# A change to a kernel

A Trainium2 kernel in raw Bass for eight cores. Each change is traced through the code before it is run; then its result is given, and at the end why.

## The inputs

The reference program's inputs, by name, type and shape, before any split over the cores:

~~~text
x: float32 [32, 100, 256]
ctx_1024: float32 [32, 361, 256]
mask_BxS2_if1: int32 [32, 361]
g_xattn: float32 [2]
g_ffn: float32 [2]
L0_xattn_Wq: float32 [256, 256]
L0_xattn_bq: float32 [256]
L0_xattn_Wk: float32 [256, 256]
L0_xattn_bk: float32 [256]
L0_xattn_Wv: float32 [256, 256]
L0_xattn_bv: float32 [256]
L0_xattn_Wo: float32 [256, 256]
L0_xattn_bo: float32 [256]
L0_ffn_w_gate: float32 [768, 256]
L0_ffn_w_up: float32 [768, 256]
L0_ffn_w_down: float32 [256, 768]
L1_xattn_wq: float32 [256, 256]
L1_xattn_wk: float32 [256, 256]
L1_xattn_wv: float32 [256, 256]
L1_xattn_wo: float32 [256, 256]
L1_xattn_rel_bias: float32 [32, 16]
L1_ffn_weight: float32 [256, 256]
~~~

## The kernel

This version passes the check below. Parts that the changes do not touch are left out, as marked.

~~~python
from contextlib import ExitStack, contextmanager
import concourse.bass as bass
from concourse import mybir
F32 = mybir.dt.float32
BF16 = mybir.dt.bfloat16
F32R = mybir.dt.float32r
I32 = mybir.dt.int32
I16 = mybir.dt.int16
U16 = mybir.dt.uint16
ALU = mybir.AluOpType
ACT = mybir.ActivationFunctionType
AX_X = mybir.AxisListType.X
RMAX = bass.bass_isa.ReduceOp.max
CORES = 8
B, T, D = 32, 100, 256
OWN = B // CORES
S = 361
H, DK = 16, 16
DV = DK + 1
C = D // 128
FF = 768
FC = FF // 128
BL = 32
G = 4
NG = B // G
GT = G * T
KC = 121
NKC = 3
# ... lines 29 to 34 left out
HALF = 8
LINE = NKC * KC + T - 1
@contextmanager
def semaphores(nc, prefix):
    taken = []
    def sem(name):
        taken.append(nc.alloc_semaphore(name=prefix + name))
        return taken[-1]
# ... lines 43 to 45 left out
def wait_from_one(eng, semaphore, value):
    if value > 0:
        eng.wait_ge(semaphore, value)
def split_product(nc, out, left, right, chunks):
    terms = [(c, a, b) for c in range(chunks) for a, b in ((0, 0), (0, 1), (1, 0))]
    for n, (c, a, b) in enumerate(terms):
        last = nc.tensor.matmul(out, left[a](c), right[b](c), start=(n == 0), stop=(n == len(terms) - 1))
    return last
# ... lines 54 to 57 left out
def load_stack(eng, tile, parts, order, t, loaded):
    row = 0
    for first, n in order:
        eng.dma_start(tile[row * DK:(row + n) * DK, :, :].rearrange("r h n -> r (h n)"),
                      parts[t, first:first + n, :, :].rearrange("p (d h) n -> (p d) (h n)", h=H)).then_inc(loaded, 16)
# ... lines 63 to 65 left out
def stage_setup0(nc, ap, dram, keep, x_first, c_first):
    with ExitStack() as ctx:
        sb = lambda n, s, d=F32: ctx.enter_context(nc.sbuf_tensor(n, s, d))
        sem = ctx.enter_context(semaphores(nc, "s_"))
        causal = sb("causal_f", [T + 1, 2, T])
# ... lines 71 to 77 stand in the diff
            (keep["ident"][:, :], ap["ident"]), (causal[:, :, :], ap["causal"]), (io[:, :], ap["ones_ident"]),
            (keep["mask"][:, :], ap["mask"]),
            (gate_in[:, 0:2], ap["g_xattn"].rearrange("(a n) -> a n", a=1).to_broadcast([128, 2])),
            (gate_in[:, 2:4], ap["g_ffn"].rearrange("(a n) -> a n", a=1).to_broadcast([128, 2])),
            (keep["select"][STACK:STACK + 2 * HALF, :], ap["select"]),
            (keep["bq"][:, :], ap["bq"]),
# ... lines 84 to 90 stand in the diff
        with nc.Block() as block:
            @block.sync
            def _(sp):
# ... lines 94 to 97 left out
            def _(pe):
# ... lines 99 to 101 left out
            def _(act):
                act.dma_start(onehot[:, :], ap["onehot"]).then_inc(line_loaded, 16)
                for dst, src in loads[1::2]:
                    act.dma_start(dst, src).then_inc(loaded, 16)
# ... lines 106 to 111 stand in the diff
                dve.wait_ge(loaded, 16 * len(loads))
# ... lines 113 to 121 stand in the diff
            @block.gpsimd
            def _(pool):
                nc.gpsimd.memset(keep["neg_half"][:, :], -0.5).then_inc(built, 1)
                nc.gpsimd.memset(keep["absmax"][:, :], 0.0).then_inc(built, 1)
# ... lines 126 to 135 left out
def weight_scales(dve, w4, n, ready):
    WMAX, STEPS = 7.0, 3
    name = w4["names"][n]
    scale, inv = w4["scale"][name][:, :], w4["inv"][name][:, :]
    blocks = w4["q"][name][:, :].rearrange("p (b i) -> p b i", i=BL)
    dve.tensor_reduce(scale, blocks, AX_X, ALU.max, apply_absolute_value=True).then_inc(ready, 1)
# ... lines 142 to 145 left out
def quantise_weights(pool, w4, k, scaled, chain):
# ... lines 147 to 155 left out
    if step == 0:
        done = pool.tensor_tensor(blocks, blocks, wide(w4["inv"]), ALU.mult)
    elif step == 1:
        done = pool.tensor_scalar(q, q, ROUND, ROUND, ALU.add, ALU.subtract)
    elif step == 2:
        done = pool.tensor_scalar(q, q, -WMAX - 1.0, WMAX, ALU.max, ALU.min)
# ... lines 162 to 170 stand in the diff
    w_names = w4["names"]
    w_blocks = {n: [(r, c) for c in range(C) for r in range(FC)] if n != "w_down" else
                [(c, r) for r in range(FC) for c in range(C)] for n in w_names}
    w_jobs = [(n, s, w_blocks[n][s:s + 4]) for n in w_names for s in range(0, C * FC, 4)]
    W_FIRST = PIECES * NG
    OWN_FIRST = W_FIRST + len(w_jobs)
# ... lines 177 to 179 left out
    BY_ACT = lambda j: W_FIRST <= j < OWN_FIRST or j < W_FIRST and j % PIECES in (X0, X1)
    TAIL = S - 2 * KC
    with ExitStack() as ctx:
        sb = lambda n, s, d=F32: ctx.enter_context(nc.sbuf_tensor("b_" + n, s, d))
        ps = lambda n, s: ctx.enter_context(nc.psum_tensor("b_" + n, s, F32))
        sem = ctx.enter_context(semaphores(nc, "b_"))
# ... lines 186 to 205 stand in the diff
        top = SC[:, 0, 4 * T:4 * T + HALF]
        ST = [ps(f"ST{n}", [128, 512]) for n in range(3)]
        PJ = ps("PJ", [128, 512])
        OP, M_ = ps("O", [128, 512]), ps("M", [128, 512])
        x_loaded = [sem(f"x_loaded{u}") for u in range(XSLOTS)]
        c_loaded, k_stored, q_stored, ks_loaded, qs_loaded = [[sem(f"{n}{u}") for u in range(2)] for n in (
            "c_loaded", "k_stored", "q_stored", "ks_loaded", "qs_loaded")]
        pad_loaded, stored = [[sem(f"{n}{u}") for u in range(SLOTS)] for n in ("pad_loaded", "stored")]
        (piece_mm, hi_ready, rest_ready, mid_ready, lo_ready, v_ready, turned, stats0, aggr0, var_eps0, rstd0_ready, xn0_ready,
         w_loaded, ones) = [sem(n) for n in (
             "piece_mm", "hi", "rest", "mid", "lo", "v", "turned", "stats0", "aggr0", "var_eps0", "rstd0", "xn0", "w_loaded",
             "ones")]
        (zeroed, pads_built, selected, s_mm, top_ready, high_ready, minus_ready, m_mm, m_ready, st_mm, p_ready, pv_mm,
         o_ready, oT_mm, rsum_ready, on_ready, onT_mm, onT_ready, y_mm, xb_ready, x1_ready, stats, aggr, var_eps,
         rstd_ready, xn_ready, xnT_mm, xnT_ready, absmax) = [sem(n) for n in (
             "zeroed", "pads_built", "selected", "s_mm", "top", "high", "minus", "m_mm", "m", "st_mm", "p", "pv_mm",
             "o", "oT_mm", "rsum", "on", "onT_mm", "onT", "y_mm", "xb", "x1", "stats", "aggr", "var_eps",
             "rstd", "xn", "xnT_mm", "xnT", "absmax")]
# ... lines 224 to 229 stand in the diff
        def w_done(t):
            return sum(3 if n % G > 1 else 1 for n in range(W_START, t))
        def bank(j):
            return ([PJ] + ST)[j % 4] if j < AHEAD else PJ
        def wait_emptied(eng, j):
# ... lines 235 to 241 stand in the diff
                if i in (OK0, OK1):
                    eng.wait_ge(rest_ready, 4 * NG + 2 * n + i - OK0 + 1)
                else:
                    eng.wait_ge(v_ready, 2 * NG + 2 * n + i - OV0 + 1)
            elif i in (V0, V1):
                eng.wait_ge(v_ready, 2 * g + i - V0 + 1)
            else:
                eng.wait_ge(rest_ready, 4 * g + {K0: 1, K1: 2, Q0: 3, Q1: 4}[i])
# ... lines 250 to 261 left out
        with nc.Block() as block:
            @block.sync
            def _(sp):
# ... lines 265 to 368 left out
                for u in range(SLOTS):
                    sp.wait_ge(stored[u], 16 * sum((2 if t < OWN else 1) for t in range(u, B - G, SLOTS)))
# ... lines 371 to 374 left out
                    sp.wait_ge(v1_stored[u], 16 * 2 * OWN // 2)
                sp.wait_ge(line_stored, 16)
# ... lines 377 to 386 stand in the diff
                    wait_emptied(pe, j - 4 if 4 <= j < AHEAD else max((n for n in range(j) if bank(n) is out), default=-1))
                    if j >= OWN_FIRST:
                        n, i = divmod(j - OWN_FIRST, OWN_PIECES)
                        if i == OK0:
                            pe.wait_ge(w1_loaded, 2 * 16)
                            pe.wait_ge(c_loaded[n % 2], 16 * C * ((NG + n + 1) // 2))
                        own = own_view(c[n % 2])
                        if i in (OK0, OK1):
                            for h in range(C):
                                last = nc.tensor.matmul(out[:, 0:S], wk1[:, h, (i - OK0) * 128:(i - OK0 + 1) * 128],
                                                        own[:, h, :], start=(h == 0), stop=(h == C - 1))
                        else:
                            for a in range(2 if i == OV0 else 1):
                                first = (2 * (i - OV0) + a) * KC
                                rows = min(KC, S - first)
                                for h in range(C):
                                    last = nc.tensor.matmul(out[0:rows, a * D:(a + 1) * D], own[:, h, first:first + rows],
                                                            wv1[:, h, :], start=(h == 0), stop=(h == C - 1))
                    elif j >= W_FIRST:
                        n, s, blocks = w_jobs[j - W_FIRST]
                        pe.wait_ge(w_chain, W_STEPS // len(w_names) * (w_names.index(n) + 1))
                        width = D if n != "w_down" else FF
                        for a, (r, cc) in enumerate(blocks):
                            last = transpose(nc, out[:, a * 128:(a + 1) * 128],
# ... lines 411 to 424 stand in the diff
                            last = transpose(nc, out[:, b * T:(b + 1) * T], xn0[:, b, (i - X0) * 128:(i - X0 + 1) * 128],
# ... lines 426 to 432 stand in the diff
                                     start=True, stop=False, skip_group_check=True)
                    for j in range(4):
                        last = nc.tensor.matmul(out[0:T, j * T:(j + 1) * T], left(heads + j), right(heads + j),
                                                start=False, stop=True, skip_group_check=True)
                    return last
                def batch(t):
                    return (t // G) % 2, slice(t % G * T, (t % G + 1) * T)
                def scores(t, h):
# ... lines 441 to 444 left out
                    if h == 0:
                        pe.wait_ge(pad_loaded[t % SLOTS], 2 * 16 * (t // SLOTS + 1))
                    wait_from_one(pe, top_ready, 2 * t + h)
                    for a in range(2):
                        last = masked(SC[:, a, :], keep["ones_ident"][:, :], pad_rhs[t % SLOTS], HALF * h + 4 * a,
# ... lines 450 to 458 left out
                def shifted(t, r):
# ... lines 460 to 463 left out
                    masked(ST[n % len(ST)], pad_lhs[t % SLOTS][:, :], keep["causal_rhs"], QUARTER * r,
                           lambda head: ks[u][:, head, cols], lambda head: qs[u][:, head, cols]).then_inc(st_mm, 1)
                def weighted_v(t, h):
                    pe.wait_ge(p_ready, 4 * t + 2 * h + 2)
                    if h == 0:
                        wait_from_one(pe, o_ready, t)
                        pe.wait_ge(v_ready, 2 * (t // G) + t % G // 2 + 1)
# ... lines 471 to 477 stand in the diff
                def turn_o(t):
                    pe.wait_ge(o_ready, t + 1)
                    wait_from_one(pe, x1_ready, t)
                    for g in range(4):
                        last = transpose(nc, M_[0:T, g * 128:(g + 1) * 128], o_sb[:, g * T:(g + 1) * T],
                                         keep["ident"][:, :])
                    last.then_inc(oT_mm, 1)
                def turn_rows(src, ready, t, first, done):
                    pe.wait_ge(ready, t + 1)
                    for cc in range(C):
                        last = transpose(nc, M_[:, first + cc * T:first + (cc + 1) * T], src[:, cc * 128:(cc + 1) * 128],
# ... lines 489 to 500 stand in the diff
                for j in range(AHEAD - 4, AHEAD):
                    wait_emptied(pe, j)
# ... lines 503 to 506 left out
                for t in range(B + 2):
                    main, ahead, tail, behind = t < B, t < B - 1, 0 < t <= B, t > 1
# ... lines 509 to 541 left out
            def _(act):
                def high(j, parts, m, bias, done_by):
# ... lines 544 to 551 left out
                def normalise(g):
                    act.wait_ge(rstd0_ready, g + 1)
                    wait_from_one(act, piece_mm, PIECES * (g - 1) + X1 + 1)
                    for b in range(G):
                        nc.scalar.activation(xn0[:, b, :], x[g % XSLOTS][:, b, :], ACT.Identity, bias=off0[:, b:b + 1],
                                             scale=rstd0[:, b:b + 1]).then_inc(xn0_ready, 1)
                def piece(j):
# ... lines 559 to 565 left out
                    if j >= OWN_FIRST:
                        n, i = divmod(j - OWN_FIRST, OWN_PIECES)
                        if i in (OK0, OK1):
                            act.wait_ge(piece_mm, j + 1)
# ... lines 570 to 573 left out
                            nc.scalar.copy(kp[n % 2][:, 0, i - OK0, 0:S], bank(j)[:, 0:S]).then_inc(hi_ready, 1)
                        elif i == OV0:
                            act.wait_ge(rest_ready, 4 * NG + 2 * n + 2)
                            nc.scalar.copy(kp[n % 2][:, 1, :, 0:S], krest[:, :, 0:S]).then_inc(mid_ready, 1)
                    elif j >= W_FIRST:
                        n, s, blocks = w_jobs[j - W_FIRST]
                        act.wait_ge(piece_mm, j + 1)
                        nc.scalar.copy(ffw[n][:, s * 128:(s + 4) * 128], bank(j)[:, :]).then_inc(turned, 1)
                    elif i in (K0, K1):
# ... lines 583 to 589 stand in the diff
                    act.wait_ge(m_mm, 2 * t + h + 1)
                    for b in range(2):
                        nc.scalar.copy(qs[t // G % 2][STACK:ROWS, HALF * h + 4 * b:HALF * h + 4 * b + 4,
                                                      t % G * T:(t % G + 1) * T],
                                       ST[(4 * t + 2 * h) % len(ST)][STACK:ROWS, 4 * T:5 * T]
                                       .rearrange("p (a n) -> p a n", a=1).to_broadcast([2 * HALF, 4, T])).then_inc(m_ready, 1)
                def exps(t, r):
                    n = 4 * t + r
                    act.wait_ge(st_mm, n + 1)
                    wait_from_one(act, pv_mm, 2 * (t - 1) + r // 2 + 1)
                    nc.scalar.activation(p[r][:, :, :].rearrange("p j n -> p (j n)"), ST[n % len(ST)][0:T, 0:4 * T],
                                         ACT.Exp).then_inc(p_ready, 1)
                def select(u, heads):
# ... lines 603 to 608 stand in the diff
                    piece(j)
                place_minus(0, 0)
                for t in range(B + 2):
                    main, ahead, tail, behind = t < B, t < B - 1, 0 < t <= B, t > 1
# ... lines 613 to 617 left out
                    if tail:
                        act.wait_ge(pv_mm, 2 * t)
                        nc.scalar.copy(o_sb[:, :], OP[:, 0:4 * T]).then_inc(o_ready, 1)
                    between(t, 1, piece)
                    if behind:
                        act.wait_ge(rstd_ready, t - 1)
                        wait_from_one(act, xnT_mm, t - 2)
                        nc.scalar.activation(xn[:, :], x1[(t - 2) % SLOTS][:, :], ACT.Identity, bias=off[:, 0:1],
                                             scale=rstd[:, 0:1]).then_inc(xn_ready, 1)
# ... lines 627 to 629 left out
                        exps(t, 2)
                        exps(t, 3)
# ... lines 632 to 638 stand in the diff
                        act.wait_ge(xnT_mm, t - 1)
                        wait_from_one(act, stored[v], 16 * sum((2 if n < OWN else 1) for n in range(v, t - 2, SLOTS)))
                        nc.scalar.copy(xnT[v][:, :, :], M_[:, C * T:2 * C * T].rearrange("p (c n) -> p c n", c=C))\
                            .then_inc(xnT_ready, 1)
                    between(t, 3, piece)
                    if t == B - 2:
                        act.wait_ge(turned, sum(BY_ACT(n) for n in range(NPIECES)))
                        nc.scalar.copy(w_gate[0][:, :], ffw["w_gate"][:, :]).then_inc(w_high, 1)
                    if t < 4:
                        heads = slice(4 * t, 4 * t + 4)
# ... lines 649 to 656 stand in the diff
                dve.memset(OP[:, :], 0.0).then_inc(zeroed, 1)
                def below(j, parts, m, bias, rest, n):
                    g = j // PIECES
                    dve.wait_ge(hi_ready, 4 * g + 2 * n + m + 1)
                    wait_from_one(dve, lo_ready, 2 * (g - 1) + n + 1)
                    dve.scalar_tensor_tensor(out=rest[:, m, :], in0=bank(j)[:, 0:GT], scalar=keep[bias][:, m:m + 1],
                                             in1=parts[g % 2][:, 0, m, :], op0=ALU.add, op1=ALU.subtract)\
                        .then_inc(rest_ready, 1)
                def normalise(g, i):
                    rows = x[g % XSLOTS]
                    if i < 2:
                        wait_from_one(dve, x_loaded[g % XSLOTS], 16 * ((g + XSLOTS - 1) // XSLOTS))
                        for b in range(2 * i, 2 * i + 2):
                            dve.bn_stats(st0[:, b, :], rows[:, b, :]).then_inc(stats0, 1)
# ... lines 671 to 678 left out
                def piece(j):
                    if j >= OWN_FIRST:
                        n, i = divmod(j - OWN_FIRST, OWN_PIECES)
                        if i in (OK0, OK1):
                            dve.wait_ge(hi_ready, 4 * NG + 2 * n + i - OK0 + 1)
                            dve.wait_ge(lo_ready, 2 * NG + n)
                            dve.tensor_tensor(krest[:, i - OK0, 0:S], bank(j)[:, 0:S], kp[n % 2][:, 0, i - OK0, 0:S],
                                              ALU.subtract).then_inc(rest_ready, 1)
                        else:
                            dve.wait_ge(pv_mm, 2 * G * (NG - 2))
                            dve.wait_ge(piece_mm, j + 1)
                            wait_from_one(dve, v1_stored[n % 2], 16 * 2 * (n // 2))
                            rows, a = (KC, slice(0, 2)) if i == OV0 else (TAIL, slice(2, 3))
                            dve.tensor_copy(va[n % 2][0:rows, a, :, 0:DK], bank(j)[0:rows, 0:(a.stop - a.start) * D]
                                            .rearrange("p (a h d) -> p a h d", h=H, d=DK)).then_inc(v_ready, 1)
                    g, i = divmod(j, PIECES)
                    if g >= NG:
                        return
                    if i in (K0, K1):
                        below(j, kp, i - K0, "bk", krest, 0)
# ... lines 699 to 713 stand in the diff
                        normalise(g + 1, i)
                def whole(j):
                    piece(j)
                    next_rows(j)
                def greatest(t, h):
# ... lines 719 to 727 left out
                    dve.wait_ge(high_ready, n + 1)
                    dve.scalar_tensor_tensor(out=minus[:, HALF:2 * HALF], in0=top, scalar=-1.0,
                                             in1=minus[:, 0:HALF], op0=ALU.mult, op1=ALU.subtract).then_inc(minus_ready, 1)
# ... lines 731 to 736 left out
                oT = M_[0:T, :].rearrange("p (h d) -> p h d", d=32)
                for t in range(B + 2):
                    main, ahead, tail, behind = t < B, t < B - 1, 0 < t <= B, t > 1
                    if behind:
                        v = (t - 2) % SLOTS
                        dve.wait_ge(y_mm, t - 1)
                        dve.wait_ge(xb_ready, t - 1)
                        if t - 2 - SLOTS < OWN:
                            wait_from_one(dve, stored[v], 16 * 2 * (t - 2 - v) // SLOTS)
                        dve.scalar_tensor_tensor(out=x1[v][:, :], in0=M_[0:T, 0:D], scalar=keep["gates"][0:T, 0:1],
                                                 in1=xb[v][:, :], op0=ALU.mult, op1=ALU.add).then_inc(x1_ready, 1)
                        dve.wait_ge(x1_ready, t - 1)
                        wait_from_one(dve, xn_ready, t - 2)
                        dve.bn_stats(st[:, :], x1[v][:, :]).then_inc(stats, 1)
# ... lines 751 to 756 left out
                    several = 2 * t >= W_FIRST - AHEAD
# ... lines 758 to 760 left out
                    if tail:
                        dve.wait_ge(oT_mm, t)
                        dve.reciprocal(rsum[:, :], oT[:, :, DK]).then_inc(rsum_ready, 1)
# ... lines 764 to 773 left out
                    if behind:
                        dve.wait_ge(xn_ready, t - 1)
# ... lines 776 to 781 stand in the diff
                        weight_scales(dve, w4, W_SCALES.index(t), w_scaled)
                    if t == B - 1:
                        dve.wait_ge(w_high, 1)
                        dve.tensor_tensor(w_gate[1][:, :], ffw["w_gate"][:, :], w_gate[0][:, :], ALU.subtract)\
                            .then_inc(w_low, 1)
            @block.gpsimd
            def _(pool):
# ... lines 789 to 808 left out
                def piece(j):
                    g, i = divmod(j, PIECES)
                    if j >= OWN_FIRST and (j - OWN_FIRST) % OWN_PIECES == OV1:
                        n = (j - OWN_FIRST) // OWN_PIECES
                        pool.wait_ge(mid_ready, 2 * NG + n + 1)
                        pool.tensor_tensor(kp[n % 2][:, 2, :, 0:S], krest[:, :, 0:S], kp[n % 2][:, 1, :, 0:S], ALU.subtract)\
                            .then_inc(lo_ready, 1)
                    if i == K1 and 0 < g <= NG:
                        lowest(g - 1, qp, qrest, 1)
                    if i == K0 and 0 < g < NG:
# ... lines 819 to 824 stand in the diff
                    if t > 1:
                        pool.wait_ge(var_eps, t - 1)
                        wait_from_one(pool, xn_ready, t - 2)
                        pool.tensor_tensor(rstd[:, :], ve[:, :], keep["neg_half"][0:T, 0:1], ALU.pow).then_inc(pow1, 1)
                        pool.wait_ge(pow1, t - 1)
                        pool.tensor_scalar(off[:, :], mv[:, 0:1], rstd[:, 0:1], -1.0, ALU.mult, ALU.mult)\
                            .then_inc(rstd_ready, 1)
                    if t < B:
                        wait_from_one(pool, x_loaded[t // G % XSLOTS], 16 * ((t // G + XSLOTS - 1) // XSLOTS))
                        wait_from_one(pool, x1_ready, t - SLOTS + 1)
                        pool.tensor_tensor(xb[t % SLOTS][:, :], x[t // G % XSLOTS][:, t % G, :], keep["bo"][:, :], ALU.add)\
                            .then_inc(xb_ready, 1)
                    for half in range(2):
                        between(t, 2 * half, piece)
                        between(t, 2 * half + 1, piece)
                        if half == 0:
                            for k in range(min(W_STEPS, w_done(t)), min(W_STEPS, w_done(t + 1))):
                                quantise_weights(pool, w4, k, w_scaled, w_chain)
def stage_ffn(nc, ap, dram, keep, ffw, w_gate, xnT, up, gate, o_own, sc):
    with ExitStack() as ctx:
        sb = lambda n, s, d=F32: ctx.enter_context(nc.sbuf_tensor("c_" + n, s, d))
        sem = ctx.enter_context(semaphores(nc, "c_"))
# ... lines 847 to 849 left out
        xq = [[sb(f"x{part}{u}", [128, C, GT], F32R) for part in ("high", "low")] for u in range(2)]
        w_up = [sb(f"w_up_{part}", [128, FC * D], F32R) for part in ("high", "low")]
# ... lines 852 to 872 left out
        M = 2 * FC
        FIRST = FC * NG
        BY_DVE, BY_POOL, BY_ACT = range(3)
        turn = lambda k: k % 3
        size_by_act = lambda k: k % 3 == 0
        with nc.Block() as block:
            @block.sync
            def _(sp):
# ... lines 881 to 884 left out
            def _(pool):
# ... lines 886 to 912 left out
            def _(pe):
# ... lines 914 to 925 left out
            def _(act):
                def high(t):
# ... lines 928 to 970 left out
            def _(dve):
# ... lines 972 to 976 left out
                dve.tensor_reduce(sc["part"][:, 0:1], keep["absmax"][:, :], AX_X, ALU.max).then_inc(part_max, 1)
                dve.wait_ge(all_max, 1)
                dve.tensor_scalar(sc["scale"][:, 0:1], sc["max"][:, 0:1], 1.0 / QMAX, 1e-12, ALU.mult, ALU.max)\
# ... lines 980 to 982 left out
                def integers(t):
                    rows = x(group(0, t))
# ... lines 985 to 993 left out
                def low(t):
# ... lines 995 to 1036 left out
                dve.tensor_reduce(sc["part"][:, 1:2], sc["stat"][:, 0, :], AX_X, ALU.max).then_inc(part_max, 1)
                dve.wait_ge(all_max, 2)
                then(dve.tensor_scalar(sc["scale"][:, 1:2], sc["max"][:, 1:2], 1.0 / QMAX, 1e-12, ALU.mult, ALU.max))
# ... lines 1040 to 1053 left out
                then(dve.tensor_reduce(sc["part"][:, 2:3], sc["stat"][:, 1, :], AX_X, ALU.max))
                dve.tensor_reduce(sc["part"][:, 3:4], sc["stat2"][:, 0:CH], AX_X, ALU.max).then_inc(part_max, 1)
                dve.wait_ge(all_max, 3)
                then(dve.tensor_scalar(sc["scale"][:, 2:3], sc["max"][:, 2:3], 1.0 / QMAX, 1e-12, ALU.mult, ALU.max))
                then(dve.tensor_scalar(sc["scale"][:, 3:4], sc["max"][:, 3:4], sc["unit"][:, 0:1], None, ALU.mult))
                then(dve.tensor_scalar(sc["scale"][:, 3:4], sc["scale"][:, 3:4], 1.0 / QMAX, 1e-12, ALU.mult, ALU.max))
# ... lines 1060 to 1073 left out
                dve.tensor_reduce(sc["part"][:, 4:5], sc["stat2"][:, 0:CH], AX_X, ALU.max).then_inc(part_max, 1)
                dve.wait_ge(all_max, 4)
                then(dve.tensor_scalar(sc["scale"][:, 4:5], sc["max"][:, 4:5], sc["unit"][:, 1:2], None, ALU.mult))
                then(dve.tensor_scalar(sc["scale"][:, 4:5], sc["scale"][:, 4:5], 1.0 / QMAX, 1e-12, ALU.mult, ALU.max))
# ... lines 1078 to 1080 left out
def stage_own(nc, ap, out, dram, keep, ffw, w_down, o_own, sc, stored):
    NP = HALF // 2
    ROWS = STACK + 2 * HALF
    SLOTS = 4
    with ExitStack() as ctx:
        sb = lambda n, s, d=F32: ctx.enter_context(nc.sbuf_tensor("h_" + n, s, d))
        ps = lambda n, s: ctx.enter_context(nc.psum_tensor("h_" + n, s, F32))
        sem = ctx.enter_context(semaphores(nc, "h_"))
        slots = lambda n, s, d=F32: [sb(f"{n}{u}", s, d) for u in range(SLOTS)]
        qs, ks = slots("qs", [ROWS, H, T], BF16), slots("ks", [ROWS, H, S], BF16)
        va, x2, x4, x3 = slots("va", [KC, NKC, H, DV]), slots("x2", [T, D]), slots("x4", [T, D]), sb("x3", [T, D])
        place = lambda n, k: ffw[n][:, k * C * D:(k + 1) * C * D].rearrange("p (c n) -> p c n", c=C)
        wq, wf, below = [place("w_gate", k) for k in range(3)]
        w1 = {"wo1": place("w_up", 0), "sign": sb("sign", [128, C, D])}
        x1 = ffw["w_up"][0:T, C * D:(C + OWN) * D].rearrange("p (t n) -> p t n", t=OWN)
        bias, biasT = sb("bias", [T, H, S]), sb("biasT", [KC, H, NKC, T])
        ON_PE = (3, 7)
        two = lambda n, s: [sb(f"{n}_{part}", s, F32R) for part in ("high", "low")]
# ... lines 1099 to 1102 left out
        o_sb, rsum, on, onT = sb("o_sb", [128, 4 * T]), sb("rsum", [T, H]), sb("on", [T, D]), sb("onT", [128, C, T])
        st, mv, ve, rstd = sb("st", [T, 1, 6]), sb("mv", [T, 1, 2]), sb("ve", [T, 1]), sb("rstd", [T, 1])
        xn, xnT = sb("xn", [T, D]), sb("xnT", [128, C, T])
# ... lines 1106 to 1109 left out
        rows = sb("rows", [T, D])
        st0, mv0, ve0, rstd0 = sb("st0", [T, 1, 6]), sb("mv0", [T, 1, 2]), sb("ve0", [T, 1]), sb("rstd0", [T, 1])
        q32, qp = sb("q32", [128, C, T]), slots("qp", [128, PARTS, C, T], BF16)
        SC = [ps(f"S{u}", [T, 512]) for u in range(2)]
        ST = [ps(f"ST{u}", [128, 2, 512]) for u in range(2)]
        OP, M_ = ps("O", [128, 512]), ps("M", [128, 512])
        Y, XT = [ST[0][0:T, u, 0:D] for u in range(2)], [ST[1][:, u, 0:C * T].rearrange("p (c n) -> p c n", c=C) for u in range(2)]
# ... lines 1117 to 1136 left out
        QUARTER = H // 4
# ... lines 1138 to 1143 left out
        with nc.Block() as block:
# ... lines 1145 to 1333 left out
            def _(act):
# ... lines 1335 to 1409 left out
            def _(dve):
# ... lines 1411 to 1542 left out
            def _(pool):
# ... lines 1544 to 1561 left out
def program(nc, ap, out):
    dram = {n: nc.dram_tensor("scratch_" + n, s, d).ap() for n, s, d in (
# ... lines 1564 to 1571 left out
    with ExitStack() as ctx:
        sb = lambda n, s, d=F32: ctx.enter_context(nc.sbuf_tensor(n, s, d))
        keep = {"ident": sb("ident", [128, 128]), "ones_ident": sb("ones_ident", [T + 1, T], BF16),
                "select": sb("select", [STACK + 2 * HALF, H]),
                "neg_half": sb("neg_half", [128, 4]), "gates": sb("gates", [128, 4]), "absmax": sb("absmax", [128, B])}
        with ExitStack() as ffn:
            sbf = lambda n, s, d=F32: ffn.enter_context(nc.sbuf_tensor(n, s, d))
            sc = {"stat": sbf("stat", [128, 2, NG]), "stat2": sbf("stat2", [128, FC // 2 * NG]), "unit": sbf("unit", [128, 3]),
                  "part": sbf("part", [128, 5]), "max": sbf("max", [128, 5]), "scale": sbf("scale", [128, 5]),
                  "inv": sbf("inv", [128, 5])}
            ffw = {n: sbf("t_" + n, [128, FC * D]) for n in ("w_down", "w_gate", "w_up")}
            w_gate = [sbf(f"w_gate_{part}", [128, FC * D], F32R) for part in ("high", "low")]
            xnT = [sbf(f"xnT{u}", [128, C, T]) for u in range(G)]
            with ExitStack() as first:
                sb0 = lambda n, s, d=F32: first.enter_context(nc.sbuf_tensor(n, s, d))
                keep0 = {"mask": sb0("mask_i", [B, T], I32), "causal_rows": sb0("causal_rows", [T, T], BF16),
                         "causal_rhs": sb0("causal_rhs", [T + 1, 4, T], BF16),
# ... lines 1589 to 1595 stand in the diff
                      "scale": {n: sb0("scale_" + n, [128, FC * D // BL]) for n in names},
# ... lines 1597 to 1603 stand in the diff
            stage_own(nc, ap, out, dram, keep, ffw, w_gate, o_own, sc, out_stored)
def host_arrays(i):
    import numpy as np
    rows = lambda w: np.ascontiguousarray(w)
    tiles = lambda w: rows(w.reshape(-1, 128, w.shape[1]).transpose(1, 0, 2).reshape(128, -1))
    a = {"x": i["x"][:, ::-1], "ctxT": rows(i["ctx_1024"].transpose(2, 0, 1)), "mask": rows(i["mask_BxS2_if1"][:, :T]),
# ... lines 1610 to 1649 left out
~~~

## The check

Each version is built for the chip and then run in the instruction-level simulator with its race detector on. The run must end, and the outputs must be finite and agree with the reference within bounds. A version can fail by a data race, a semaphore race, a deadlock, NaN or inf, wrong values, a read of memory that it has not written, or a refusal by the build. The simulator fills memory that was never written with NaN and refuses most reads of bytes that still belong to an earlier tile.

## Change 1, to the kernel above

~~~diff
--- before.py
+++ after.py
@@ -71,7 +71,9 @@
         io = sb("io_f", [T + 1, T])
         gate_in = sb("gate_in", [128, 4])
         rel, onehot = sb("rel_sb", [32, H]), sb("onehot_sb", [32, LINE])
+        raw = {w: sb("raw_" + w, [128, C, D]) for w in ("wk", "wv", "wq", "wo")}
         LP = ctx.enter_context(nc.psum_tensor("s_LP", [H, 512], F32))
+        high_ready = sem("high")
         loaded, built, gated, line_loaded, line_mm, line_ready = [sem(n) for n in (
             "loaded", "built", "gated", "line_loaded", "line_mm", "line")]
         loads = [
@@ -84,7 +86,7 @@
             (keep["bk"][:, :], ap["bk"]),
             (keep["bv"][:, :], ap["bv"].rearrange("(a n) -> a n", a=1).to_broadcast([T, D])),
             (keep["bo"][:, :], ap["bo"].rearrange("(a n) -> a n", a=1).to_broadcast([T, D])),
-        ] + [(keep[w][:, :, :], ap[w].rearrange("(c p) n -> p c n", p=128)) for w in ("wk", "wv", "wq", "wo")]
+        ] + [(raw[w][:, :, :], ap[w].rearrange("(c p) n -> p c n", p=128)) for w in raw]
         first = [(c_first[:, h, :, :], ap["ctxT"][h * 128:(h + 1) * 128, 0:G, 0:T]) for h in range(C)] + [
             (x_first[:, :, :], ap["x"][0:G, :, :].rearrange("b q d -> q b d"))]
         loads = loads[:5] + first + loads[5:]
@@ -106,6 +108,9 @@
                 act.wait_ge(line_mm, 1)
                 nc.scalar.copy(keep["line"][:, :], LP[:, 0:LINE]).then_inc(line_ready, 1)
                 act.wait_ge(loaded, 16 * len(loads))
+                for w in raw:
+                    nc.scalar.activation(keep[w][0][:, :, :], raw[w][:, :, :], ACT.Copy,
+                                         scale=DK ** -0.5 if w == "wq" else 1.0).then_inc(high_ready, 1)
                 nc.scalar.activation(keep["gates"][:, :], gate_in[:, :], ACT.Tanh).then_inc(gated, 1)
             @block.vector
             def _(dve):
@@ -113,9 +118,12 @@
                 dve.tensor_copy(keep["causal_rows"][:, :], causal[0:T, 0, :]).then_inc(built, 1)
                 dve.tensor_copy(keep["causal_rhs"][:, :, :], causal[:, 1:2, :].to_broadcast([T + 1, 4, T])).then_inc(built, 1)
                 dve.tensor_copy(keep["ones_ident"][:, :], io[:, :]).then_inc(built, 1)
-                for name in ("wq", "bq"):
-                    at = (slice(None),) * len(keep[name].shape)
-                    dve.tensor_scalar(keep[name][at], keep[name][at], DK ** -0.5, None, ALU.mult).then_inc(built, 1)
+                dve.tensor_scalar(keep["bq"][:, :], keep["bq"][:, :], DK ** -0.5, None, ALU.mult).then_inc(built, 1)
+                for n, w in enumerate(raw):
+                    dve.wait_ge(high_ready, n + 1)
+                    dve.scalar_tensor_tensor(out=keep[w][1][:, :, :], in0=raw[w][:, :, :],
+                                             scalar=DK ** -0.5 if w == "wq" else 1.0, in1=keep[w][0][:, :, :],
+                                             op0=ALU.mult, op1=ALU.subtract).then_inc(built, 1)
                 dve.wait_ge(gated, 1)
                 dve.tensor_scalar(keep["bo"][:, :], keep["bo"][:, :], keep["gates"][0:T, 0:1], None, ALU.mult)\
                     .then_inc(built, 1)
@@ -162,9 +170,9 @@
     else:
         done = pool.tensor_tensor(blocks, blocks, wide(w4["scale"]), ALU.mult)
     done.then_inc(chain, 1)
-def stage_attn0(nc, ap, dram, keep, w4, ffw, w_gate, xnT, x_first, c_first):
+def stage_attn0(nc, ap, dram, keep, w4, ffw, w_gate, xnT, x_first, c_first, c_parts):
     ROWS = STACK + 2 * HALF
-    SLOTS, XSLOTS, QUARTER = 4, 4, HALF // 2
+    SLOTS, XSLOTS, VSLOTS, QUARTER = 4, 3, 4, HALF // 2
     K0, K1, V0, V1, X0, X1, Q0, Q1 = range(8)
     PIECES = 8
     AHEAD = 16
@@ -186,20 +194,22 @@
         ring = lambda n, k, s, d=F32: [sb(f"{n}{u}", s, d) for u in range(k)]
         x = [x_first] + [sb(f"x{u}", [T, G, D]) for u in range(1, XSLOTS)]
         c = [c_first, sb("c1", [128, C, G, T])]
-        xn0, xnT0 = sb("rows", [T, G, D]), sb("rowsT", [128, C, GT])
+        xn0 = sb("rows", [T, G, D])
+        xT = [sb(f"rowsT_{part}", [128, C, GT], F32R) for part in ("high", "low")]
         st0, mv0, ve0, rstd0 = sb("st0", [T, G, 6]), sb("mv0", [T, G, 2]), sb("ve0", [T, G]), sb("rstd0", [T, G])
         off0, off = sb("off0", [T, G]), sb("off", [T, 1])
         wk1, wv1 = sb("wk1", [128, C, D]), sb("wv1", [128, C, D])
         krest, qrest = sb("krest", [128, C, GT]), sb("qrest", [128, C, GT])
         kp, qp = ring("kp", 2, [128, PARTS, C, GT], BF16), ring("qp", 2, [128, PARTS, C, GT], BF16)
-        va = ring("va", XSLOTS, [KC, G, H, DV])
+        va = ring("va", VSLOTS, [KC, G, H, DV])
         qs, ks = ring("qs", 2, [ROWS, H, GT], BF16), ring("ks", 2, [ROWS, H, GT], BF16)
         xb, x1 = ring("xb", SLOTS, [T, D]), ring("x1", SLOTS, [T, D])
         pad_lhs, pad_rhs = ring("pad_lhs", SLOTS, [T + 1, T], BF16), ring("pad_rhs", SLOTS, [T + 1, 4, T], BF16)
         padded, pads = sb("padded", [B, T]), sb("pads", [B, T], BF16)
         minus = sb("minus", [T, 2 * HALF], BF16)
         p = ring("p", 4, [T, QUARTER, T])
-        o_sb, rsum, on, onT = sb("o_sb", [128, 4 * T]), sb("rsum", [T, H]), sb("on", [T, D]), sb("onT", [128, C, T])
+        o_sb, rsum, on = sb("o_sb", [128, 4 * T]), sb("rsum", [T, H]), sb("on", [T, D])
+        onT = [sb(f"onT_{part}", [128, C, T], F32R) for part in ("high", "low")]
         st, mv, ve, rstd = sb("st", [T, 6]), sb("mv", [T, 2]), sb("ve", [T, 1]), sb("rstd", [T, 1])
         xn = sb("xn", [T, D])
         SC = ps("S", [T, 2, 512])
@@ -224,6 +234,7 @@
         mask_eq, mask_neg, mask_stored = sem("mask_eq"), sem("mask_neg"), sem("mask_stored")
         w1_loaded, w_high, w_low = sem("w1_loaded"), sem("w_high"), sem("w_low")
         k1_stored, v1_stored = [[sem(f"{n}{u}") for u in range(2)] for n in ("k1_stored", "v1_stored")]
+        c_high, c_low, x_low, onT_low = sem("c_high"), sem("c_low"), sem("x_low"), sem("onT_low")
         pow0, times0, pow1 = sem("pow0"), sem("times0"), sem("pow1")
         line_stored, w_scaled, w_chain = sem("line_stored"), sem("w_scaled"), sem("w_chain")
         W_SCALES, W_START, W_STEPS = (0, 6, 10), 1, 4 * 4 * len(w_names)
@@ -235,7 +246,9 @@
             if j < 0:
                 return
             g, i = divmod(j, PIECES)
-            if BY_ACT(j):
+            if j < W_FIRST and i in (X0, X1):
+                eng.wait_ge(x_low, 2 * g + i - X0 + 1)
+            elif BY_ACT(j):
                 eng.wait_ge(turned, sum(BY_ACT(n) for n in range(j + 1)))
             elif j >= OWN_FIRST:
                 n, i = divmod(j - OWN_FIRST, OWN_PIECES)
@@ -377,10 +390,8 @@
             @block.tensor
             def _(pe):
                 def project(out, w, m, rhs):
-                    for h in range(C):
-                        last = nc.tensor.matmul(out, keep[w][:, h, m * 128:(m + 1) * 128], rhs(h),
-                                                start=(h == 0), stop=(h == C - 1))
-                    return last
+                    return split_product(nc, out, [lambda h, a=a: keep[w][a][:, h, m * 128:(m + 1) * 128] for a in range(2)],
+                                         [lambda h, a=a: rhs[a][:, h, :] for a in range(2)], C)
                 def piece(j):
                     g, i = divmod(j, PIECES)
                     out = bank(j)
@@ -411,14 +422,14 @@
                                              w4["q"][n][:, r * width + cc * 128:r * width + (cc + 1) * 128],
                                              keep["ident"][:, :])
                     elif i in (K0, K1):
-                        wait_from_one(pe, c_loaded[g % 2], 16 * C * ((g + 1) // 2))
-                        last = project(out[:, 0:GT], "wk", i - K0,
-                                       lambda h: c[g % 2][:, h, :, :].rearrange("p b n -> p (b n)"))
+                        pe.wait_ge(c_low, g + 1)
+                        last = project(out[:, 0:GT], "wk", i - K0, c_parts)
                     elif i in (V0, V1):
                         for b in range(2):
-                            for h in range(C):
-                                last = nc.tensor.matmul(out[0:T, b * D:(b + 1) * D], c[g % 2][:, h, 2 * (i - V0) + b, :],
-                                                        keep["wv"][:, h, :], start=(h == 0), stop=(h == C - 1))
+                            at = slice((2 * (i - V0) + b) * T, (2 * (i - V0) + b + 1) * T)
+                            last = split_product(nc, out[0:T, b * D:(b + 1) * D],
+                                                 [lambda h, a=a: c_parts[a][:, h, at] for a in range(2)],
+                                                 [lambda h, a=a: keep["wv"][a][:, h, :] for a in range(2)], C)
                     elif i in (X0, X1):
                         pe.wait_ge(xn0_ready, G * (g + 1))
                         for b in range(G):
@@ -426,7 +437,7 @@
                                              keep["ident"][0:T, 0:T])
                     else:
                         wait_emptied(pe, PIECES * g + X1)
-                        last = project(out[:, 0:GT], "wq", i - Q0, lambda h: xnT0[:, h, :])
+                        last = project(out[:, 0:GT], "wq", i - Q0, xT)
                     last.then_inc(piece_mm, 1)
                 def masked(out, lhs, rhs, heads, left, right):
                     nc.tensor.matmul(out[0:T, 0:4 * T], lhs, rhs[:, :, :].rearrange("p a n -> p (a n)"),
@@ -471,7 +482,7 @@
                     for j in range(HALF):
                         head = HALF * h + j
                         g, r = head // 4, 32 * (head % 4)
-                        last = nc.tensor.matmul(OP[r:r + DV, g * T:(g + 1) * T], va[t // G % XSLOTS][0:T, t % G, head, :],
+                        last = nc.tensor.matmul(OP[r:r + DV, g * T:(g + 1) * T], va[t // G % VSLOTS][0:T, t % G, head, :],
                                                 p[2 * h + j // QUARTER][:, j % QUARTER, :],
                                                 start=True, stop=True, tile_position=(0, r), skip_group_check=True)
                     last.then_inc(pv_mm, 1)
@@ -489,12 +500,10 @@
                                          keep["ident"][0:T, 0:T])
                     last.then_inc(done, 1)
                 def out_product(t):
-                    pe.wait_ge(onT_ready, t + 1)
+                    pe.wait_ge(onT_low, t + 1)
                     wait_from_one(pe, xnT_ready, t)
-                    for cc in range(C):
-                        last = nc.tensor.matmul(M_[0:T, 0:D], onT[:, cc, :], keep["wo"][:, cc, :],
-                                                start=(cc == 0), stop=(cc == C - 1))
-                    last.then_inc(y_mm, 1)
+                    split_product(nc, M_[0:T, 0:D], [lambda cc, a=a: onT[a][:, cc, :] for a in range(2)],
+                                  [lambda cc, a=a: keep["wo"][a][:, cc, :] for a in range(2)], C).then_inc(y_mm, 1)
                 for j in range(AHEAD):
                     piece(j)
                 scores(0, 0)
@@ -583,7 +592,7 @@
                         high(j, kp, i - K0, "bk", k_stored)
                     elif i in (X0, X1):
                         act.wait_ge(piece_mm, j + 1)
-                        nc.scalar.copy(xnT0[:, i - X0, :], bank(j)[:, 0:GT]).then_inc(turned, 1)
+                        nc.scalar.copy(xT[0][:, i - X0, :], bank(j)[:, 0:GT]).then_inc(turned, 1)
                     elif i in (Q0, Q1):
                         high(j, qp, i - Q0, "bq", q_stored)
                 def place_minus(t, h):
@@ -603,6 +612,7 @@
                     nc.scalar.copy(ks[u][STACK:ROWS, heads, :], keep["select"][STACK:ROWS, heads]
                                    .rearrange("p (h n) -> p h n", n=1).to_broadcast([2 * HALF, heads.stop - heads.start, GT]))\
                         .then_inc(selected, 1)
+                nc.scalar.copy(c_parts[0], c_first[:, :, :, :].rearrange("p c b n -> p c (b n)")).then_inc(c_high, 1)
                 select(0, slice(0, H))
                 normalise(0)
                 for j in range(AHEAD):
@@ -632,7 +642,7 @@
                     between(t, 2, piece)
                     if tail:
                         act.wait_ge(onT_mm, t)
-                        nc.scalar.copy(onT[:, :, :], M_[:, 0:C * T].rearrange("p (c n) -> p c n", c=C))\
+                        nc.scalar.copy(onT[0][:, :, :], M_[:, 0:C * T].rearrange("p (c n) -> p c n", c=C))\
                             .then_inc(onT_ready, 1)
                     if behind:
                         v = (t - 2) % SLOTS
@@ -649,8 +659,13 @@
                         select(1, heads)
             @block.vector
             def _(dve):
+                def c_below(g):
+                    dve.wait_ge(c_high, g + 1)
+                    dve.tensor_tensor(c_parts[1], c[g % 2][:, :, :, :].rearrange("p c b n -> p c (b n)"), c_parts[0],
+                                      ALU.subtract).then_inc(c_low, 1)
                 dve.tensor_scalar(padded[:, :], keep["mask"][:, :], 0.0, None, ALU.is_equal).then_inc(mask_eq, 1)
-                for u in range(XSLOTS):
+                c_below(0)
+                for u in range(VSLOTS):
                     dve.memset(va[u][:, :, :, DK:DV], 1.0).then_inc(ones, 1)
                 dve.wait_ge(mask_eq, 1)
                 dve.tensor_scalar(pads[:, :], padded[:, :], NEG, None, ALU.mult).then_inc(mask_neg, 1)
@@ -699,15 +714,21 @@
                     elif i in (V0, V1):
                         b = 2 * (i - V0)
                         if g == 0:
-                            dve.wait_ge(ones, XSLOTS)
+                            dve.wait_ge(ones, VSLOTS)
                         dve.wait_ge(piece_mm, j + 1)
-                        wait_from_one(dve, pv_mm, 2 * G * (g - XSLOTS + 1))
-                        dve.tensor_tensor(va[g % XSLOTS][0:T, b:b + 2, :, 0:DK],
+                        wait_from_one(dve, pv_mm, 2 * G * (g - VSLOTS + 1))
+                        dve.tensor_tensor(va[g % VSLOTS][0:T, b:b + 2, :, 0:DK],
                                           bank(j)[0:T, :].rearrange("p (b h d) -> p b h d", b=2, h=H),
                                           keep["bv"][:, :].rearrange("p (b h d) -> p b h d", b=1, h=H)
                                           .to_broadcast([T, 2, H, DK]), ALU.add).then_inc(v_ready, 1)
+                    elif i in (X0, X1):
+                        dve.wait_ge(turned, sum(BY_ACT(n) for n in range(j + 1)))
+                        dve.tensor_tensor(xT[1][:, i - X0, :], bank(j)[:, 0:GT], xT[0][:, i - X0, :], ALU.subtract)\
+                            .then_inc(x_low, 1)
                     elif i in (Q0, Q1):
                         below(j, qp, i - Q0, "bq", qrest, 1)
+                        if i == Q1 and g + 1 < NG:
+                            c_below(g + 1)
                 def next_rows(j):
                     g, i = divmod(j - Q0, PIECES)
                     if i < 3 and 0 <= g < NG - 1:
@@ -776,6 +797,10 @@
                         dve.tensor_reduce(keep["absmax"][0:T, t - 2:t - 1], xn[:, :], AX_X, ALU.max,
                                           apply_absolute_value=True).then_inc(absmax, 1)
                     between(t, 2, whole)
+                    if tail:
+                        dve.wait_ge(onT_ready, t)
+                        dve.tensor_tensor(onT[1][:, :, :], M_[:, 0:C * T].rearrange("p (c n) -> p c n", c=C), onT[0][:, :, :],
+                                          ALU.subtract).then_inc(onT_low, 1)
                     between(t, 3, whole)
                     if t in W_SCALES:
                         dve.wait_ge(w_loaded, 16 * len(w_names))
@@ -819,6 +844,11 @@
                         turn_variance(g)
                     if i == V1 and g < NG:
                         lowest(g, kp, krest, 0)
+                    if i == X1 and g + 1 < NG:
+                        pool.wait_ge(c_loaded[(g + 1) % 2], 16 * C * ((g + 2) // 2))
+                        pool.wait_ge(piece_mm, PIECES * g + V1 + 1)
+                        pool.tensor_copy(c_parts[0], c[(g + 1) % 2][:, :, :, :].rearrange("p c b n -> p c (b n)"))\
+                            .then_inc(c_high, 1)
                 for j in range(AHEAD):
                     piece(j)
                 for t in range(B + 2):
@@ -1589,7 +1619,9 @@
                          "line": sb0("line", [H, LINE]),
                          "bq": sb0("bq_sb", [128, C]), "bk": sb0("bk_sb", [128, C]),
                          "bv": sb0("bv_sb", [T, D]), "bo": sb0("bo_sb", [T, D])}
-                keep0.update((w, sb0(w + "_sb", [128, C, D])) for w in ("wq", "wk", "wv", "wo"))
+                keep0.update((w, [sb0(f"{w}_{part}", [128, C, D], F32R) for part in ("high", "low")]) for w in ("wv", "wq", "wo"))
+                spare = lambda a, n, m: [t[:, a:a + n * m].rearrange("p (c n) -> p c n", c=n) for t in w_gate]
+                keep0["wk"], c_parts = spare(C * GT, C, D), spare(0, C, GT)
                 keep0.update(keep)
                 names = ("w_gate", "w_up", "w_down")
                 w4 = {"names": names, "q": {n: sb0("q_" + n, [128, FC * D]) for n in names},
@@ -1597,7 +1629,7 @@
                       "inv": {n: sb0("inv_" + n, [128, FC * D // BL]) for n in names}}
                 x_first, c_first = sb0("x_first", [T, G, D]), sb0("c_first", [128, C, G, T])
                 stage_setup0(nc, ap, dram, keep0, x_first, c_first)
-                stage_attn0(nc, ap, dram, keep0, w4, ffw, w_gate, xnT, x_first, c_first)
+                stage_attn0(nc, ap, dram, keep0, w4, ffw, w_gate, xnT, x_first, c_first, c_parts)
             o_own = sbf("o_own", [128, FC, GT])
             with nc.sbuf_tensor("up", [128, FC, B * T], F32) as up, nc.sbuf_tensor("gate", [128, FC, B * T], F32) as gate:
                 stage_ffn(nc, ap, dram, keep, ffw, w_gate, xnT, up, gate, o_own, sc)
~~~

### Trace

1. The hunks, in order.
 - Setup buffers: adds four `raw` tiles and the semaphore `high_ready`. The four weights now load into `raw`.
 - Setup ACT and DVE: ACT writes `keep[w][0]`, and DVE writes `keep[w][1]` as scaled raw minus high.
 - `stage_attn0`: gains `c_parts`. XSLOTS goes 4→3, and VSLOTS=4 now governs `va`. `xT` and `onT` become F32R pairs.
 - Semaphores `c_high`, `c_low`, `x_low` and `onT_low` are added. `wait_emptied` uses `x_low` for X0/X1.
 - PE: K, V, Q and the output product become `split_product`.
 - ACT: copies `xT[0]`, `onT[0]`, and `c_parts[0]` for group 0.
 - DVE: `c_below`, the low part of `xT`, and the low part of `onT` (a new read of bank `M_`).
 - Pool: copies `c_parts[0]` for groups 1 to 7.
 - `program`: wv, wq and wo become pairs. wk and `c_parts` live in `w_gate`.

2. Setup. Does DVE read the high part before ACT writes it? DVE waits `high_ready` n+1, and ACT increments it once per weight in `raw` order (wk, wv, wq, wo). Both engines wait for `loaded`. wq is scaled by 0.25 on both sides, and the other three by 1.0. `bq` is still scaled once. ACT reads `raw` in SBUF and writes F32R in SBUF; DVE does the same with two SBUF tensors starting at partition 0. Closed.

3. Overlays in `w_gate`. Each part has FC*D = 1536 columns. `c_parts` takes 0..799 and wk takes 800..1311, so they are disjoint and in bounds. Does the final weight copy overwrite a live operand? At t == 30 ACT waits for every `turned` increment before `nc.scalar.copy(w_gate[0]...)`. The last of those belongs to a weight piece (j ≥ W_FIRST = 64), which PE issues after all K and V pieces of group 7, and the Trainium skill's tensor engine page says matmuls complete in program order. DVE writes `w_gate[1]` after `w_high`. Own pieces use `wk1` and `wv1`. Closed.

4. `c_parts` over groups.
 - Group 0: ACT copies and makes `c_high` 1. DVE's `c_below(0)` waits for 1 and makes `c_low` 1. PE K0 waits `c_low` 1.
 - Group 1: Pool at j=5 waits `piece_mm` 4, so V1 of group 0 has finished reading. It copies and makes `c_high` 2. DVE at j=7 waits 2, writes the low part, and `c_low` is 2. PE at j=8 waits 2.
 - Group 4: Pool at j=29 waits `c_loaded[0]` for 16*2*2 = 64 and `piece_mm` 28.
 - Group 7: Pool at j=53 waits `c_loaded[1]` for 16*2*4 = 128. At g=7 no further copy is made.
 Can ACT's and Pool's increments of `c_high` be confused? Pool's first follows `piece_mm` 4, which follows `c_low` 1, which follows ACT's increment. They are ordered.

5. Reuse of `c[...]`. The SP waits for reloading are left out. A wait for the V pieces of a group would also cover the new readers, because PE K0 of that group waits for `c_low`, after both Pool and DVE reads. No fault can be established there.

6. `xT`. At j=4 ACT waits `piece_mm` 5 and writes `xT[0]`. DVE waits `turned` for that piece, reads the bank and increments `x_low` to 1; j=5 gives 2. Q0 calls `wait_emptied(pe, 8g + X1)`, which demands 2g+2. At g=1, ACT's write at j=12 waits `piece_mm` 13, past Q1 at j=7, and DVE's write follows ACT. Bank users are serial: PE, ACT, DVE, then PE after `x_low`. Closed by `eng.wait_ge(x_low, 2 * g + i - X0 + 1)`.

7. Three x slots. The load for group 3 goes into slot 0. Waits use (g + 2)//3: group 1 gives 1, group 3 gives 1, group 4 gives 2, group 7 gives 3, which match the loads of each slot. If two pieces per t follow AHEAD=16, Q0 of group 2 (j=22) falls at t=3, and Pool's last `xb` read of group 0 is at the head of t=3. That is tight but has no printed cycle. The SP lines and `between` are left out.

8. `va`. DVE waits `pv_mm` for 2*4*(g−3), and the ring still has four slots. PE indexes with `% VSLOTS`. Closed.

9. Operands of `split_product`. Both sides are F32R each time: `keep[w]` with `c_parts` or `xT`, and `onT` with wo. Widths are 400 and 256 fp32, inside one bank. Six terms start once and stop once; the two V products in one bank run one after the other on disjoint columns, so clearing the bits does no harm to the first, completed one. Pool's new copy is SBUF to SBUF. Closed.

10. Space: wv, wq and wo add 6144 bytes, wk leaves (−2048), `xT` adds 3200, `onT` adds 800, and x drops 4096. The net is +4000 bytes. The total cannot be formed from the print, because lines that it needs, the value of `PARTS` among them, are left out.

11. `onT`. ACT in iteration t does `act.wait_ge(onT_mm, t)`, copies `M_[:, 0:C*T]` to `onT[0]`, and makes `onT_ready` t. DVE then does `dve.wait_ge(onT_ready, t)` and reads the same columns 0..199 into `onT[1]`. PE's product waits `onT_low`, so PE does not overwrite `M_[0:T, 0:D]` too early. Overwrite of `onT[0]` by ACT in the next iteration follows the next `onT_mm`. The exact placement of PE's calls is left out, so no deadlock is claimed.

12. Who else touches bank `M_` during DVE's new read? Right after the `onT` copy, ACT has, when `behind`, `act.wait_ge(xnT_mm, t - 1)`, a wait on `stored[v]`, and a copy of `M_[:, C*T:2*C*T]`, columns 200..399. `M_` is one [128, 512] fp32 tensor, hence one 2 KiB bank, and both reads cover 128 partitions. Does some wait put ACT's second copy after DVE's read?
 - Take t=2. ACT waits `xnT_mm` 1, and the `stored` target is 0. Neither comes from `onT_low`.
 - Could PE make `xnT_mm` late, behind `out_product`? `out_product(1)` waits `xnT_ready` 1, which is ACT's copy in this same iteration, so `xnT_mm` 1 comes before the product. PE, the only printed consumer of `onT_low`, waits for it only in `out_product`.
 - Could DVE be ordered after ACT's second copy? Its printed waits are `onT_ready` 2 and, earlier, pieces and `xn_ready`; none is `xnT_ready` 1.
 So DVE's read and ACT's xnT copy are both released by the end of ACT's first copy. The same holds at t=16 and up to t=32.

13. Does it matter that both only read, on disjoint columns? The Trainium skill's PSUM page says any two engines on one bank × quadrant at once collide, ACT read with DVE read included and disjoint columns included, with wrong data returned. Previously both copies were ACT's and thus serial on one queue. The change moved half of the work to a second engine without ordering it against the neighbour.

14. Ranking. The other new buffers close by the waits quoted in steps 2 to 6. The fault met first is the PSUM bank conflict on `M_` at t=2, between DVE's `onT[1]` subtraction and ACT's `xnT` copy. It is unordered by every printed wait and likely to overlap in time. The remaining doubt is whether the detector counts two reads as a conflict, and the left-out PE order. The forecast is a data race of the bank-conflict kind.

Verdict before the run: it fails with a data race (chance of passing: 36 in 100).

### Result

The version failed with a data race.

~~~text
PsumBankConflict: PSUM bank conflict (core 0): DVE READ(b_M) and the earlier Activation READ(b_M) both use PSUM bank 7, partitions 0-31, and nothing orders them: the earlier instruction is Activation instruction #84 and engine DVE is only synchronized with Activation instructions through #83.
Prior Instruction I-4457 : ACT TensorCopy wait:S[b_xnT_mm]>=1 out=[dt.float32@xnT0_set:[[200, 128], [1, 200]]] in=[dt.float32@b_M_set+200:[[512, 128], [1, 200]]]  update:S[b_xnT]++1
Current Instruction I-5671 : DVE TensorTensor wait:S[b_onT]>=2 out=[dt.float32r@b_onT_low_set:[[200, 128], [1, 200]]] in=[dt.float32@b_M_set:[[512, 128], [1, 200]], dt.float32r@b_onT_high_set:[[200, 128], [1, 200]]] op=AluOpType.subtract  update:S[b_onT_low]++1
~~~

## Trying a fix

Step 12 found it: DVE's `b_onT` >= 2 subtraction and Activation #84, the `b_M`+200 copy, share bank 7, while DVE is synchronized only through #83. DVE must wait for `xnT_ready` t-1, which also places its read after PE's write of those columns.

~~~diff
--- before.py
+++ after.py
@@ -800,4 +800,5 @@
                     if tail:
                         dve.wait_ge(onT_ready, t)
+                        wait_from_one(dve, xnT_ready, t - 1)
                         dve.tensor_tensor(onT[1][:, :, :], M_[:, 0:C * T].rearrange("p (c n) -> p c n", c=C), onT[0][:, :, :],
                                           ALU.subtract).then_inc(onT_low, 1)
~~~

The count t-1 is reached by ACT's xnT copy of the same iteration, so DVE reads `M_` after it; at t=1 the wait vanishes. No cycle shows: `xnT_mm` must precede `out_product`, the only printed wait on `onT_low`, and the copy needs nothing later from DVE. Left-out PE and SP order could still close one, and the three x slots may hide another fault. No space changes. A pass is more likely than not. Chance of passing: 76 in 100.

The patched version deadlocked.

~~~text
DeadlockException: Deadlock detected!
simulate(): machine quiescent with 10 timeline(s) still parked — deadlock:
  Core 0: DVE waits for SP, SP waits for DVE.
  Core 0: DVE is stuck at I-5709 (BNStats, kernel.py:685): b_x_loaded0 (Sem104) is 0 and must be >= 16. SP I-228 (DMACopy, kernel.py:281) would add 16, but comes 2 instructions after I-224, where SP is stuck; 1 more instruction would add to it.
  Core 0: SP is stuck at I-224 (DMACopy, kernel.py:349): b_x1 (Sem159) is 2 and must be >= 3. DVE I-5726 (TensorScalarPtr, kernel.py:767) would add 1, but comes 11 instructions after I-5709, where DVE is stuck; 29 more instructions would add to it.
  Core 0: ACT is stuck at I-4496 (TensorCopy, kernel.py:601): b_m_mm (Sem146) is 9 and must be >= 10. PE I-1098 (Matmult, kernel.py:467) would add 1, but comes 8 instructions after I-1089, where PE is stuck; 54 more instructions would add to it.
[cut]
~~~

### A second try, on top of the first

The bank conflict on `M_` no longer shows, and a fault it hid does. With XSLOTS = 3, group 3's rows reuse slot 0. At t=3, piece j=22 gives `divmod(22 - 6, 8)` = (2, 0), so DVE runs `normalise(3, 0)` and needs `b_x_loaded0` >= 16. SP's load is 2 instructions behind I-224, where SP needs `b_x1` >= 3; it is 2, and DVE adds the third only at t=4, `t - 2` = 2. The four slots gave group 3 a slot of its own; the line with XSLOTS is the fault. Later statistics would likely hold up Pool's `turn_variance`. A repair restores the fourth slot without growing SBUF: `xn0`, also T x G x D fp32, can lie in `ffw["w_down"]`, first written by weight pieces after every X piece.

~~~diff
--- before.py
+++ after.py
@@ -173,5 +173,5 @@
 def stage_attn0(nc, ap, dram, keep, w4, ffw, w_gate, xnT, x_first, c_first, c_parts):
     ROWS = STACK + 2 * HALF
-    SLOTS, XSLOTS, VSLOTS, QUARTER = 4, 3, 4, HALF // 2
+    SLOTS, XSLOTS, VSLOTS, QUARTER = 4, 4, 4, HALF // 2
     K0, K1, V0, V1, X0, X1, Q0, Q1 = range(8)
     PIECES = 8
@@ -195,5 +195,5 @@
         x = [x_first] + [sb(f"x{u}", [T, G, D]) for u in range(1, XSLOTS)]
         c = [c_first, sb("c1", [128, C, G, T])]
-        xn0 = sb("rows", [T, G, D])
+        xn0 = ffw["w_down"][0:T, 0:G * D].rearrange("p (b n) -> p b n", b=G)
         xT = [sb(f"rowsT_{part}", [128, C, GT], F32R) for part in ("high", "low")]
         st0, mv0, ve0, rstd0 = sb("st0", [T, G, 6]), sb("mv0", [T, G, 2]), sb("ve0", [T, G]), sb("rstd0", [T, G])
~~~

Group 3 no longer depends on a reload behind `x1_ready`, and the slot schedule is that of the passing kernel. The extra 4096 bytes per partition are taken back from `rows`. The view spans 1024 of 1536 columns; ACT overwrites it only after `piece_mm` above 64, past PE's last X transpose. Risks are a left-out use of `ffw` before that and a further fault after t=3. Both seem small. Chance of passing: 80 in 100.

The patched version passed the check.

The pass confirms both mends together: the DVE wait orders the two reads of `M_`, and the fourth slot ends the deadlock; the patched version was not run on a chip. No run tested the move of `xn0` into `ffw["w_down"]` alone. The patch cures both. It gives up `XSLOTS` = 3 and the overlap of DVE's subtraction with ACT's `xnT` copy. ACT could perhaps instead wait for `onT_low` before that copy; this was not run. The remark on `turn_variance` was a guess.

## Why change 1 failed

The rule that decides the first fault is in the Trainium skill's PSUM page: two engines may not use one bank × quadrant at once, reads included. In the passing kernel both reads of `M_` were ACT copies on one strict FIFO queue, which kept them apart without a semaphore. By that page a chip is harmed too when the reads overlap: status 1004 and mostly wrong data (not run).

The second fault follows another rule. A load that refills a ring slot must not sit in its queue behind an instruction that waits for work which the load's reader does only later. With four slots, group 3 went into a slot that nothing had used, so its first load had no earlier group to wait for. With three it had to reuse slot 0, and the lookahead of `normalise(g + 1, i)` then asked for the rows before DVE had released the DMA ahead of them, which waits for `x1_ready` 3.

The trace in hindsight. The forecast was right, and for the real cause. Step 12 decided it, and step 13 supplied the read-against-read rule. The result settles step 14's doubt whether two reads count as a conflict.

Step 7 missed the second fault. It counted the loads of each slot and placed Pool's last `xb` read, but did not set DVE's `bn_stats` for the next group against SP's queue order. It found the three slots tight with no printed cycle; the first try's run shows that they deadlock at t=3. SP's lines are left out, so its place in the queue shows only in that message. The cycle comes after t=2, so the failing run stopped before it.

Three statements are inexact, and none changes the forecast. Step 12's list of DVE's printed waits leaves out, among others, `y_mm`, `xb_ready`, `x1_ready` and `oT_mm`; at t=2 `y_mm` 1 comes from `out_product(0)`, which needs no `xnT_ready`, so the omitted waits do not order the pair either. Its claim that both reads are released by the end of ACT's first copy also assumes that `xnT_mm` 1 has arrived by then, which PE's left-out call order would have to show. Step 13 says that half of the work moved to a second engine, but ACT still makes both copies and DVE's read of `M_` is an added one.

Steps 5 and 11 rested partly on left-out lines. The pass of the patched version, which keeps those parts of the change, shows no fault there.

To carry over. When a change gives an engine a new read or write of a PSUM bank, list the other engines' accesses to the same bank and quadrants, disjoint columns and plain reads included, and find what orders each against the new access. When it also takes a slot from a ring, find the earliest reader of each refilled slot and check that nothing ahead of the load in its queue waits for that reader's later work.
